# A change to a kernel

A Trainium2 kernel in raw Bass. Each change is traced through the code before it is run; then its result is given, and at the end why.

## The inputs

The reference program's inputs, by name, type and shape:

~~~text
x: float32 [6250, 256]
src: int32 [200000]
dst: int32 [200000]
L0_gnn_W: float32 [256, 256]
L0_gnn_att_src: float32 [4, 64]
L0_gnn_att_dst: float32 [4, 64]
L0_gnn_bias: float32 [256]
L0_mix_w_qkv: float32 [256, 768]
L0_mix_b_qkv: float32 [768]
L0_mix_kln_g: float32 [32]
L0_mix_kln_b: float32 [32]
L0_mix_vln_g: float32 [32]
L0_mix_vln_b: float32 [32]
L0_mix_w1: float32 [256, 256]
L0_mix_b1: float32 [256]
L0_mix_w2: float32 [256, 256]
L0_mix_b2: float32 [256]
L0_ffn_gamma: float32 [256]
L0_ffn_beta: float32 [256]
L0_ffn_Wr: float32 [256, 8]
L0_ffn_br: float32 [8]
L0_ffn_W1: float32 [8, 256, 512]
L0_ffn_b1: float32 [8, 512]
L0_ffn_W2: float32 [8, 512, 256]
L0_ffn_b2: float32 [8, 256]
~~~

## The kernel

This version passes the check below. Parts that the changes do not touch are left out, as marked.

~~~python
import math
from contextlib import ExitStack, contextmanager
import concourse.bass as bass
from concourse import mybir
P = 128
F32 = mybir.dt.float32
I32 = mybir.dt.int32
BF16 = mybir.dt.bfloat16
U32 = mybir.dt.uint32
ALU = mybir.AluOpType
ACT = mybir.ActivationFunctionType
AX_X = mybir.AxisListType.X
EPS = 1e-5
SLOPE = 0.2
HEADS = 4
MH = 8
GB = 4
CHUNK = 7
# ... lines 19 to 21 left out
EG = 8
GE = EG * P
RING = 4
# ... lines 25 to 33 left out
def gps_layer(nc, x, src, dst, gnn_W, att_src, att_dst, gnn_bias, w_qkv, b_qkv, kln_g, kln_b, vln_g, vln_b,
              w1, b1, w2, b2, gamma, beta, Wr, br, W1, fb1, W2, fb2, out):
    N, D = x.shape
    E = src.shape[0]
    NT = -(-N // P)
    TAIL = N - (NT - 1) * P
    FULL = NT - 1
    NSB = -(-E // SB)
    PAD = (NSB + 1) * SB - E
# ... lines 43 to 48 stand in the diff
    EXT = HW_ + 2 * HEADS
    KT = D // P
    HC = D // MH
    NE, _, H = W1.shape
    HK = H // P
    CHUNKS = NT // CHUNK
# ... lines 55 to 65 left out
    node_table = nc.dram_tensor("node_table", (NT * P, HW_), F32).ap()
# ... lines 67 to 74 left out
    SETS = tuple(zip((FULL,) + tuple(c - 1 for c in CUTS), CUTS + (1,)))
# ... lines 76 to 78 left out
    mix_at, route_at, table_at, final_at = {}, {}, [], {}
# ... lines 80 to 99 left out
    job_at, job_step, mix_number, last_job = {}, {}, {}, []
    for t in range(FULL, -1, -1):
        mix_number[t] = len(job_step)
        job_at[mix_at[t]] = (len(job_step), "mix", t, 0)
# ... lines 104 to 120 left out
    tiles_in = [range(hi, lo - 1, -1) for hi, lo in SETS]
# ... lines 122 to 126 left out
    for f, t in enumerate(others + list(tiles_in[-1])):
        if f < IN_LOOP:
            final_at[t] = job_step[last_job[0]] + 6 + f
        elif f < len(others):
            final_at[t] = after_gathers + (f - IN_LOOP) // TAIL_RATE
        else:
# ... lines 133 to 139 stand in the diff
        return [n for n in range(f) if spot_of(n) == spot_of(f)]
    turn_number = {}
    for s in range(STEPS):
# ... lines 143 to 152 left out
    with ExitStack() as ctx:
        def sem(name):
            return ctx.enter_context(nc.semaphore(name))
        def sb(name, shape, dt=F32, c=ctx):
            return c.enter_context(nc.sbuf_tensor(name, shape, dt))
        ident = sb("ident", [P, P])
        node_ids = sb("node_ids", [P, NT])
        iota8 = sb("iota8", [P, NE])
        ones_all = sb("ones_all", [P, P])
        eps_col = sb("eps_col", [P, 1])
# ... lines 163 to 167 left out
        acc = sb("acc", [P, NT + 1, HW_])
        minus_id = sb("minus_id", [P, 1])
        smax = sb("smax", [P, 2 * HEADS + 1])
        smax_all = sb("smax_all", [P, 2 * HEADS + 1])
# ... lines 172 to 196 left out
        W2_f = sb("W2_f", [P, NE, HK, D], c=edge_life)
        in_W1 = lambda lo, n: W1_f[:].rearrange("p e k n -> p (e k n)")[:, lo:lo + n]
# ... lines 199 to 217 left out
        scale_x, shift_x, rstd_x = (xin[:, 1, v * NT:(v + 1) * NT] for v in range(3))
        w1_c = in_W2(6656, KT * D).rearrange("p (k n) -> p k n", k=KT)
        slot_ids = in_W2(6528, P)
        raw = in_W1(7168, NT * 2 * HEADS).rearrange("p (t a) -> p t a", t=NT)
        psA = [ctx.enter_context(nc.psum_tensor(f"psA{q}", [P, 512], F32)) for q in range(2)]
        psB = [ctx.enter_context(nc.psum_tensor(f"psB{q}", [P, 512], F32)) for q in range(2)]
        psC = [ctx.enter_context(nc.psum_tensor(f"psC{q}", [P, 512], F32)) for q in range(2)]
        psD = [ctx.enter_context(nc.psum_tensor(f"psD{q}", [P, 512], F32)) for q in range(2)]
# ... lines 226 to 358 left out
        with phase() as (ph, sem):
            pad = lambda n: sb(n, [1, GT * P], c=ph)
            W_ext = sb("W_ext", [P, KT, HW_], c=ph)
# ... lines 362 to 365 left out
            mv_x = sb("mv_x", [P, NT, 2], c=ph)
            std_x = sb("std_x", [P, NT], c=ph)
# ... lines 368 to 371 left out
            local = sb("local", [P, GT, GE], BF16, c=ph)
            slot_i = sb("slot_i", [P, GT, GE], I32, c=ph)
# ... lines 374 to 383 stand in the diff
            first_diag = in_W2(5248, 2 * GT * P).rearrange("p (w k n) -> p w k n", w=2, k=GT)
# ... lines 385 to 390 left out
            tile_i = sb("tile_i", [1, GT * P], I32, c=ph)
# ... lines 392 to 398 stand in the diff
            x_in = [sem(f"x_in{c}") for c in range(CHUNKS)]
            xT_out = [sem(f"xT_out{v}") for v in range(6)]
# ... lines 401 to 408 stand in the diff
            rows_summed, rows_centred, qkv_summed, qkv_centred, w1_summed = (sem(n) for n in (
                "rows_summed", "rows_centred", "qkv_summed", "qkv_centred", "w1_summed"))
# ... lines 411 to 419 left out
            smax_ready, smin_ready, smax_spread, span_ready, over_ready, any_ready = (sem(n) for n in (
                "smax_ready", "smin_ready", "smax_spread", "span_ready", "over_ready", "any_ready"))
            turn_banks = (psC[0], psC[1], psD[0], psD[1])
# ... lines 423 to 445 stand in the diff
                        lo, hi = (k * P + a) * GE, (k * P + b) * GE
                        sp.dma_start(dst_g[a:b, k], dst[lo:hi].rearrange("(p e) -> p e", e=GE)).then_inc(dst_in, 16)
                        sp.dma_start(last_g[a:b, k:k + 1], dst[lo:hi].rearrange("(p e) -> p e", e=GE)[:, GE - 1:GE],
# ... lines 449 to 494 stand in the diff
                            act.wait_ge(xT_out[t % 6], 16 * (t // 6))
                            act.wait_ge(h_done, t - 5)
# ... lines 497 to 513 stand in the diff
                            act.dma_start(to, frm).then_inc(loads_done, 16)
                        if t == 1:
                            act.dma_start(wqkv_s[:], w_qkv.rearrange("(k p) n -> p k n", p=P)).then_inc(qkv_in, 16)
                        if t == 2:
                            act.dma_start(bqkv_b, b_qkv.partition_broadcast(P)).then_inc(qkv_in, 16)
# ... lines 519 to 521 left out
                        if t == 2 * CHUNK:
# ... lines 523 to 540 stand in the diff
                            last = pe.transpose(psA[t % 2][:, k * P:(k + 1) * P], acc[:, t, k * P:(k + 1) * P], ident[:])
                        last.then_inc(turned, 1)
                    def node_row(t):
                        pe.wait_ge(xT_ready, t + 1)
                        if t >= 2:
                            pe.wait_ge(h_copied, t - 1)
# ... lines 547 to 549 left out
                    def column_sums(bank, cols, weights):
                        for k in range(KT):
                            last = pe.matmul(bank[:, cols], ones_all[:], weights(k), start=(k == 0), stop=(k == KT - 1))
# ... lines 553 to 559 stand in the diff
                        pe.wait_ge(loads_done, 16 * len(LOADS))
                        pe.wait_ge(slot_taken, 4)
                        column_sums(psC[1], slice(0, D), lambda k: w1_s[:, k]).then_inc(w1_summed, 1)
# ... lines 563 to 581 left out
                    def turn_queries():
# ... lines 583 to 593 left out
                        for w in range(4):
# ... lines 595 to 606 stand in the diff
                            turn(t + 2)
# ... lines 608 to 616 left out
                        if t == 41:
# ... lines 618 to 643 stand in the diff
                        for k in range(KT):
                            centred(wqkv_s[:, k, 0:2 * D], psC[0][:, 0:2 * D]).then_inc(qkv_centred, 1)
                            centred(wqkv_s[:, k, 2 * D:3 * D], psD[0][:, 0:D]).then_inc(qkv_centred, 1)
                    def mix_weights():
                        dve.wait_ge(w1_summed, 1)
                        for k in range(KT):
# ... lines 650 to 664 stand in the diff
                                last = dve.tensor_reduce(W_ext[:, k, D + HEADS * w:D + HEADS * (w + 1)],
                                                         att_prod[:, k].rearrange("p (h c) -> p h c", h=HEADS), AX_X, ALU.add)
                            last.then_inc(att_cols_ready, 1)
# ... lines 668 to 766 left out
                    def query_columns():
                        dve.wait_ge(wq_turned, 1)
                        for hf in range(KT):
                            dve.tensor_copy(wqT[:, hf], psC[hf][:, 0:D])
                        dve.wait_ge(bq_turned, 1)
                        dve.wait_ge(cols_done, 1)
# ... lines 773 to 794 stand in the diff
                    for t in range(NT):
# ... lines 796 to 806 stand in the diff
                        if t == 4:
# ... lines 808 to 850 left out
                            query_columns()
# ... lines 852 to 865 stand in the diff
                    dve.tensor_scalar(over[:, HEADS:2 * HEADS], smax_all[0:1, 0:HEADS], MAX_TOP, None, ALU.is_gt).then_inc(over_ready, 1)
                    dve.tensor_scalar(over[:, 2 * HEADS:3 * HEADS], smax_all[0:1, 0:HEADS], -MAX_TOP, None, ALU.is_lt).then_inc(over_ready, 1)
                    dve.wait_ge(beyond_ready, 4)
                    dve.tensor_tensor(over[:, 3 * HEADS:3 * HEADS + 2], late_two[:], smax_all[0:1, 2 * HEADS:].broadcast_to([1, 2]), ALU.max).then_inc(over_ready, 1)
# ... lines 870 to 873 left out
        with phase() as (ph, loop_sem):
            def sem(name):
                return loop_sem("loop_" + name)
            rows_g = sb("rows_g", [P, RING, EG, HW_], c=ph)
# ... lines 878 to 882 left out
            base = W2_f[:, 0]
# ... lines 884 to 892 left out
            after = sb("after_f", [P, P], c=ph)
# ... lines 894 to 953 left out
            scratch = psD[0][:, 2 * P:2 * P + D]
            down_at, logits_at, count_at, total_at = slice(0, D), slice(D, D + NE), slice(D + 16, D + 16 + NE), slice(D + 32, D + 32 + NE)
            gathered = [sem(f"gathered{r}") for r in range(RING)]
# ... lines 957 to 962 left out
            up_done, hb_ready, gelu_done, h_turned, hT_ready, down_done, ys_ready = (sem("j_" + n) for n in (
# ... lines 964 to 972 left out
            den_ready, gat_ready, x1_ready, mv_ready, std_ready, xd_ready = (sem("r_" + n) for n in (
# ... lines 974 to 978 left out
            ex_ready, share_ready, w_ready = sem("r_ex_ready"), sem("r_share_ready"), sem("r_w_ready")
# ... lines 980 to 989 stand in the diff
# ... lines 990 to 992 left out
            def small_writes(s):
                return (sum(1 for n in job_step if job_step[n] + 2 < s), sum(1 for t in route_at if route_at[t] + 3 < s),
                        sum(1 for t in route_at if t and route_at[t] + 4 < s), sum(1 for at in table_at if at - 1 < s))
# ... lines 996 to 1007 left out
            with nc.Block() as block:
                @block.sync
                def _(sp):
# ... lines 1011 to 1098 left out
                    with sp.If(general_value(sp) == 0):
# ... lines 1100 to 1105 left out
                        for s in range(STEPS + LAG):
# ... lines 1107 to 1149 left out
                                    fills(x)
# ... lines 1151 to 1157 stand in the diff
                        sp.wait_ge(y0_out, 16)
                        for v in range(2 + TAIL_SPOTS):
                            sp.wait_ge(y_out[v], 16 * sum(1 for f in range(len(final_at)) if spot_of(f) == v))
                @block.gpsimd
                def _(pool):
                    def gather(s):
                        g, r = NG - 1 - s, s % RING
# ... lines 1165 to 1171 stand in the diff
                    def scatter(t):
# ... lines 1173 to 1181 left out
                    def collect(t):
# ... lines 1183 to 1189 left out
                        for c in range(2):
                            pool.indirect_dma_start(out=final_home(f)[0][0:rows, c], out_offset=None, in_=set_dram[x],
# ... lines 1192 to 1201 stand in the diff
                            for t in range(FULL, 0, -1):
# ... lines 1203 to 1208 left out
                def _(dve):
# ... lines 1210 to 1214 left out
                    def picks(s):
# ... lines 1216 to 1218 left out
                        dve.tensor_tensor(pick_e[:, r], ids_here.unsqueeze(1).broadcast_to([P, EG, P]),
                                          slot_all[:, g].unsqueeze(2).broadcast_to([P, EG, P]), ALU.is_equal).then_inc(pick_e_ready, 1)
                    def weights(s):
                        r = s % RING
                        dve.wait_ge(picked, s + 1)
                        if s >= 1:
# ... lines 1225 to 1231 stand in the diff
                        dve.tensor_tensor(p_both[:], rows_g[:, r, :, D:HW_], whole, ALU.mult).then_inc(p_both_ready, 1)
# ... lines 1233 to 1235 left out
                        dve.tensor_reduce(p_here, p_both[:].rearrange("p j (a h) -> p j h a", a=2), AX_X, ALU.max).then_inc(p_ready, 1)
# ... lines 1237 to 1271 left out
                    def small_written(s):
                        downs, routed, counts, tables = small_writes(s)
# ... lines 1274 to 1281 left out
                    def result(n, kind, a, k):
# ... lines 1283 to 1285 left out
                        if kind == "mix":
                            rows = tile_rows(a)
                            dve.wait_ge(lifted, n + 1)
                            dve.tensor_tensor(ys[0:rows, u], ps_small[0:rows, down_at], base[0:rows, n % 4], ALU.add).then_inc(ys_ready, 1)
                        if kind == "block":
                            dve.tensor_tensor(ys[:, u], ps_small[:, down_at], bias_row[:, n % 4, H:], ALU.add).then_inc(ys_ready, 1)
                        if kind == "dense":
                            dve.wait_ge(w_ready, 1)
# ... lines 1294 to 1300 stand in the diff
                    def denominators(t):
                        i, rows = route_number(t), tile_rows(t)
                        dve.wait_ge(added, 2 * min(route_at[t], NG))
# ... lines 1304 to 1468 left out
                    def kv_normed(e):
# ... lines 1470 to 1473 left out
                        dve.reciprocal(kvrstd[0:rows, 0:n], kvstd[0:rows, 0:n]).then_inc(kv_inv, 1)
                        dve.wait_ge(kv_inv, e + 1)
                        then(kv_both(dve, rows, n))
                        kv_scaled(dve, rows, 2 * (e % 2), n).then_inc(kv_kn, 1)
# ... lines 1478 to 1483 stand in the diff
                        dve.memset(hid[:, 0:D], 0.0).then_inc(consts_ready, 1)
                        dve.memset(seen[:], 0.0).then_inc(consts_ready, 1)
                        dve.memset(full_at[:], 0.0).then_inc(consts_ready, 1)
                        dve.memset(gaps[:], 0.0)
                        dve.memset(places[:], 0)
                        dve.memset(pads[:], 0.0)
# ... lines 1490 to 1496 stand in the diff
                            if s < NG:
                                weights(s)
# ... lines 1499 to 1548 left out
                            if route_at[0] + 5 == s:
# ... lines 1550 to 1556 stand in the diff
                    def node_picks(s):
                        r = s % AHEAD
                        act.wait_ge(local_in[r], 16 * (s // AHEAD + 1))
                        act.activation(local_row[:, r], local_row[:, r], ACT.Abs, bias=minus_id[:]).then_inc(away_ready, 1)
# ... lines 1561 to 1602 left out
                    def root(t):
                        i, rows = route_number(t), tile_rows(t)
                        act.wait_ge(mv_ready, i + 1)
                        act.activation(std_r[0:rows], mv_r[0:rows, 1:2], ACT.Sqrt, bias=eps_sq[0:rows], scale=1.0 + EPS).then_inc(std_ready, 1)
# ... lines 1607 to 1613 left out
                    def exponentials(x):
                        hi, lo = (0, 0) if x == len(SETS) else SETS[x]
                        act.wait_ge(x1_first, 16 * FIRST_KEPT)
                        act.wait_ge(gap_ready, route_number(lo) + 1)
                        act.activation(ex[:, lo:hi + 1], gaps[:, lo:hi + 1], ACT.Exp).then_inc(ex_ready, 1)
# ... lines 1619 to 1677 left out
                def _(pe):
# ... lines 1679 to 1740 left out
                    def turn_h(n, kind, a, k):
# ... lines 1742 to 1745 left out
                        for c in range(parts):
                            last = pe.transpose(ps_hT[:, c * P:c * P + rows], hid[0:rows, c * P:(c + 1) * P], ident[0:rows, 0:rows])
# ... lines 1748 to 1754 stand in the diff
                        if counts > small_writes(s - 1)[2]:
# ... lines 1756 to 1758 left out
                    def down(n, kind, a, k):
# ... lines 1760 to 1768 left out
                        if kind == "block":
                            e = experts.pop(n)
                            if first_block[a] + k == 0:
                                pe.wait_ge(weights_2, 32)
# ... lines 1773 to 1780 stand in the diff
                        pe.wait_ge(xd_ready, i + 1)
# ... lines 1782 to 1861 left out
        def sem(name):
            return nc.alloc_semaphore(name)
# ... lines 1864 to 2186 left out
                    dve.tensor_tensor(at, at, psB[0][:, 0:AW].unsqueeze(1), ALU.add).then_inc(g["added"], 1)
# ... lines 2188 to 2235 left out
            after = sb("after", [P, P], c=ph)
# ... lines 2237 to 2253 left out
            both = sb("both", [P, 2, NE], c=ph)
# ... lines 2255 to 2278 left out
            f = {n: sem("f_" + n) for n in names}
            f_set, f_tri, totals_done, blk_chain, blk_ready, fill_ready, fills_out, empty_out, blk_out, blk_in = (
                sem("f_" + n) for n in "set tri totals_done blk_chain blk_ready fill_ready fills_out empty_out blk_out blk_in".split())
# ... lines 2282 to 2328 left out
                def moments(k, from_, from_ready):
                    def step(i, q, rows, it):
                        dve.wait_ge(from_ready, i + 1)
                        dve.sem_inc(dve_gate, 1)
                        dve.bn_stats(stats[0:rows, q], from_(i, q, rows)).then_inc(ln_stats[k], 1)
                    return step
                def mean_variance(k):
                    def step(i, q, rows, it):
                        dve.wait_ge(ln_stats[k], i + 1)
                        dve.sem_inc(dve_gate, 1)
                        dve.bn_aggr(mv[0:rows, q], stats[0:rows, q]).then_inc(ln_mv[k], 1)
                    return step
# ... lines 2341 to 2835 left out
~~~

## The check

Each version is built for the chip and then run in the instruction-level simulator with its race detector on. The run must end, and the outputs must be finite and agree with the reference within bounds. A version can fail by a data race, a semaphore race, a deadlock, NaN or inf, wrong values, a read of memory that it has not written, or a refusal by the build. The simulator fills memory that was never written with NaN and refuses most reads of bytes that still belong to an earlier tile.

## Change 1, to the kernel above

~~~diff
--- before.py
+++ after.py
@@ -43,6 +43,7 @@
     NG = -(-E // GE)
     FG = E // GE
     GT = -(-NG // P)
+    LAST_COLS = -(-(E - FG * GE) // P)
     C = D // HEADS
     HW_ = D + 2 * HEADS
     AW = D + HEADS
@@ -133,7 +134,8 @@
             final_at[t] = job_step[last_job[-1]] + 4 + (f - len(others)) // TAIL_RATE
     final_number = {t: f for f, t in enumerate(final_at)}
     assert job_step[last_job[0]] + 6 + IN_LOOP < after_gathers and job_step[last_job[-2]] + 6 <= after_gathers
-    STEPS = max(max(job_at) + 5, max(final_at.values()) + 4)
+    sum_at = {t: final_at[t] + (4 if t in tiles_in[-1] else 2) for t in final_at}
+    STEPS = max(max(job_at) + 5, max(sum_at.values()) + 2)
     def spot_of(f):
         return f % 2 if f < IN_LOOP else 2 + (f - IN_LOOP) % TAIL_SPOTS
     def before_it(f):
@@ -374,10 +376,10 @@
             src_f = in_W1(0, GT * GE).rearrange("p (k e) -> p k e", k=GT)
             slot_f = in_W1(2048, GT * GE).rearrange("p (k e) -> p k e", k=GT)
             falls = in_W1(4096, GT * GE).rearrange("p (k e) -> p k e", k=GT)[:, :, 0:GE - 1]
-            att_b = in_W1(6144, 2 * D).rearrange("p (w n) -> p w n", w=2)
+            att_row = in_W1(6144, 2 * D)[0:1]
             att_prod = in_W1(6656, KT * D).rearrange("p (k n) -> p k n", k=KT)
             wq_c = att_prod
-            bq_c = att_b[0:1, 0]
+            bq_c = att_row[:, 0:D]
             wkv_sum = in_W1(7568, KT * MH * 2).rearrange("p (k h s) -> p k h s", k=KT, s=2)
             bkv_sum = in_W1(7600, MH * 2).rearrange("p (h s) -> p h s", s=2)
             ln_rows = in_W1(7616, 4 * P)[0:1].rearrange("p (w j c) -> p w j c", w=4, c=HC)
@@ -392,7 +394,10 @@
             last_i = sb("last_i", [1, GT * P], I32, c=ph)
             reach = sb("reach", [P, GT], c=ph)
             bad = sb("bad", [P, 4, GT], c=ph)
-            smin = sb("smin", [P, HEADS], c=ph)
+            max_part = sb("max_part", [P, 2, HEADS], c=ph)
+            min_part = sb("min_part", [P, 2, HEADS], c=ph)
+            tops = sb("tops", [2 * HEADS + 1, 1], c=ph)
+            top_diag = sb("top_diag", [2 * HEADS + 1, 2 * HEADS + 1], c=ph)
             span = sb("span", [1, HEADS], c=ph)
             over = sb("over", [1, 3 * HEADS + 2], c=ph)
             any_over = sb("any_over", [1, 1], c=ph)
@@ -401,8 +406,11 @@
             table_out, local_out = sem("table_out"), sem("local_out")
             groups_set, dst_in, src_in, last_in = sem("groups_set"), sem("t_dst_in"), sem("t_src_in"), sem("last_in")
             att_in, qkv_in, loads_done = sem("att_in"), sem("qkv_in"), sem("loads_done")
-            consts_set, ident_zero, ones_set, tail_zero, mask_zero, prep_set = (sem(n) for n in (
-                "consts_set", "ident_zero", "ones_set", "tail_zero", "mask_zero", "prep_set"))
+            consts_set, ones_set, tail_zero, mask_zero, ids_ready, row_ids_ready, eps_set = (sem(n) for n in (
+                "consts_set", "ones_set", "tail_zero", "mask_zero", "ids_ready", "row_ids_ready", "eps_set"))
+            x_first, att_row_in, att_spread, att_summed = (sem(n) for n in ("x_first", "att_row_in", "att_spread", "att_summed"))
+            tops_turned, tops_ready, top_diag_ready, partial_ready, last_max_ready = (sem(n) for n in (
+                "tops_turned", "tops_ready", "top_diag_ready", "partial_ready", "last_max_ready"))
             stats_ready, mv_ready, std_ready, rstd_ready, ident_set, turned, xT_ready, h_done, h_copied, raw_kept, exps_ready = (sem(n) for n in (
                 "stats_ready", "mv_ready", "std_ready", "rstd_ready", "ident_set", "turned", "xT_ready", "h_done", "h_copied", "raw_kept", "exps_ready"))
             att_prod_ready, att_cols_ready, limits_set, bound_set = (sem(n) for n in ("att_prod_ready", "att_cols_ready", "limits_set", "bound_set"))
@@ -423,23 +431,30 @@
             counts = (P, NG - P)
             group_rows = ((0, P, 0), (0, (FG - P) // 32 * 32, 1), ((FG - P) // 32 * 32, FG - P, 1))
             chunk = lambda c: slice(c * CHUNK, (c + 1) * CHUNK)
+            PIECES = [(c * CHUNK, (c + 1) * CHUNK) for c in range(CHUNKS - 1)] + [((CHUNKS - 1) * CHUNK, NT - 3), (NT - 3, NT)]
+            SPREADS = [(0, 2), (2, CHUNK)] + [(c * CHUNK, (c + 1) * CHUNK) for c in range(1, CHUNKS)]
+            spread_of = lambda t: next(n for n, (lo, hi) in enumerate(SPREADS) if lo <= t < hi)
+            piece = lambda n: slice(*PIECES[n])
             raw_at = {15: 0, 17: 1, 30: 2, 32: 3, 36: 4, 43: 5}
-            rows_weighed = {20: (0, 1), 37: (2, 3, 4), 44: (5,)}
+            rows_weighed = {20: (0, 1), 37: (2, 3, 4), 44: (5,), 47: (6,)}
             with nc.Block() as block:
                 @block.sync
                 def _(sp):
                     def load_x(c):
                         lo, hi = c * CHUNK, min((c + 1) * CHUNK, FULL)
+                        if c == 0:
+                            sp.dma_start(acc[:, 0:2, 0:D], x[0:2 * P].rearrange("(t p) n -> p t n", p=P)).then_inc(x_first, 16)
+                            lo = 2
                         sp.dma_start(acc[:, lo:hi, 0:D], x[lo * P:hi * P].rearrange("(t p) n -> p t n", p=P)).then_inc(x_in[c], 16)
                         if hi == FULL:
                             sp.wait_ge(tail_zero, 1)
                             sp.dma_start(acc[0:TAIL, FULL, 0:D], x[FULL * P:N]).then_inc(x_in[c], 16)
-                    def keep_rows(c):
-                        sp.wait_ge(exps_ready, 2 * (c + 1))
-                        sp.dma_start(node_table[c * CHUNK * P:(c + 1) * CHUNK * P].rearrange("(t p) n -> p t n", p=P),
-                                     acc[:, chunk(c), 0:HW_]).then_inc(table_out, 16)
+                    def keep_rows(n):
+                        lo, hi = PIECES[n]
+                        sp.wait_ge(exps_ready, 2 * (n + 1))
+                        sp.dma_start(node_table[lo * P:hi * P].rearrange("(t p) n -> p t n", p=P),
+                                     acc[:, lo:hi, 0:HW_]).then_inc(table_out, 16)
                     load_x(0)
-                    load_x(1)
                     sp.wait_ge(groups_set, 3)
                     at = FG - P
                     for a, b, k in group_rows:
@@ -449,46 +464,40 @@
                                      allow_slow_non_contiguous=True).then_inc(last_in, 16)
                     sp.dma_start(dst_g[at:at + 1, 1, 0:E - FG * GE], dst[FG * GE:E].unsqueeze(0)).then_inc(dst_in, 16)
                     sp.dma_start(last_g[at:at + 1, 1:2], dst[E - 1:E].unsqueeze(0)).then_inc(last_in, 16)
-                    for c in range(2, CHUNKS):
+                    for c in range(1, 4):
                         load_x(c)
                     for a, b, k in group_rows:
                         lo, hi = (k * P + a) * GE, (k * P + b) * GE
                         sp.dma_start(src_g[a:b, k], src[lo:hi].rearrange("(p e) -> p e", e=GE)).then_inc(src_in, 16)
                     sp.dma_start(src_g[at:at + 1, 1, 0:E - FG * GE], src[FG * GE:E].unsqueeze(0)).then_inc(src_in, 16)
+                    for c in range(4, CHUNKS):
+                        load_x(c)
                     sp.wait_ge(local_ready, GT)
                     sp.dma_start(local_dram.rearrange("(k p) e -> p k e", p=P), local[:]).then_inc(local_out, 16)
-                    for c in range(CHUNKS):
-                        keep_rows(c)
-                    sp.wait_ge(table_out, 16 * CHUNKS)
+                    for n in range(len(PIECES)):
+                        keep_rows(n)
+                    sp.wait_ge(table_out, 16 * len(PIECES))
                     for v in range(6):
                         sp.wait_ge(xT_out[v], 16 * len(range(v, NT, 6)))
                     sp.wait_ge(local_out, 16)
                 @block.gpsimd
                 def _(pool):
-                    pool.memset(ident[:], 0.0).then_inc(ident_zero, 1)
                     pool.memset(dst_g[:, 1], PADDED).then_inc(groups_set, 1)
                     pool.memset(src_g[:, 1], 0).then_inc(groups_set, 1)
                     pool.memset(last_g[:], 0).then_inc(groups_set, 1)
                     pool.memset(limits[:], 1.0e9).then_inc(limits_set, 1)
-                    pool.wait_ge(ident_zero, 1)
-                    pool.affine_select(out=ident[:], in_=ident[:], compare_op=ALU.not_equal, fill=1.0, base=0,
-                                       pattern=[[-1, P]], channel_multiplier=1).then_inc(ident_set, 1)
-                    for ids, step, mult in ((node_ids[:], P, 1), (slot_ids, 1, 0), (iota8[:], 1, 0)):
-                        pool.iota(ids, pattern=[[step, ids.shape[1]]], base=0, channel_multiplier=mult,
-                                  allow_small_or_imprecise_dtypes=True).then_inc(consts_set, 1)
                     pool.wait_ge(limits_set, 1)
                     for g in bounds:
                         pool.memset(limits[:, g:g + 1], float(bounds[g])).then_inc(bound_set, 1)
                     for t in range(NT):
                         pool.wait_ge(xT_ready, t + 1)
                         pool.dma_start(xT_dram[t], xT6[:, t % 6]).then_inc(xT_out[t % 6], 16)
-                    pool.wait_ge(smax_ready, 3)
-                    pool.partition_all_reduce(smax_all[:], smax[:], P, bass.bass_isa.ReduceOp.max).then_inc(smax_spread, 1)
                 @block.scalar
                 def _(act):
                     def root(c):
-                        act.wait_ge(mv_ready, CHUNK * (c + 1))
-                        act.activation(std_x[:, chunk(c)], mv_x[:, chunk(c), 1], ACT.Sqrt, bias=eps_col[:]).then_inc(std_ready, 1)
+                        lo, hi = SPREADS[c]
+                        act.wait_ge(mv_ready, hi)
+                        act.activation(std_x[:, lo:hi], mv_x[:, lo:hi, 1], ACT.Sqrt, bias=eps_col[:]).then_inc(std_ready, 1)
                     def turn(t):
                         act.wait_ge(turned, t + 1)
                         if t >= 6:
@@ -497,17 +506,19 @@
                         act.activation(xT6[:, t % 6], psA[t % 2][:, 0:KT * P].rearrange("p (k n) -> p k n", k=KT), ACT.Copy).then_inc(xT_ready, 1)
                     def node_row(t):
                         act.wait_ge(h_done, t + 1)
-                        act.wait_ge(rstd_ready, t // CHUNK + 1)
+                        act.wait_ge(rstd_ready, spread_of(t) + 1)
                         act.activation(acc[:, t, 0:HW_], psB[t % 2][:, 0:HW_], ACT.Copy, scale=rstd_x[:, t:t + 1]).then_inc(h_copied, 1)
-                    def exponentials(c):
-                        act.wait_ge(raw_kept, c + 1)
-                        act.activation(acc[:, chunk(c), D:D + HEADS], raw[:, chunk(c), 0:HEADS], ACT.Exp).then_inc(exps_ready, 1)
-                        act.activation(acc[:, chunk(c), D + HEADS:HW_], raw[:, chunk(c), 0:HEADS], ACT.Exp, scale=SLOPE).then_inc(exps_ready, 1)
+                    def exponentials(n):
+                        act.wait_ge(raw_kept, n + 1)
+                        act.activation(acc[:, piece(n), D:D + HEADS], raw[:, piece(n), 0:HEADS], ACT.Exp).then_inc(exps_ready, 1)
+                        act.activation(acc[:, piece(n), D + HEADS:HW_], raw[:, piece(n), 0:HEADS], ACT.Exp, scale=SLOPE).then_inc(exps_ready, 1)
+                    act.dma_start(W_ext[:, :, 0:D], gnn_W.rearrange("(k p) n -> p k n", p=P)).then_inc(att_in, 16)
                     for w, a in enumerate((att_src, att_dst)):
-                        act.dma_start(att_b[:, w], a.rearrange("h c -> (h c)").partition_broadcast(P)).then_inc(att_in, 16)
-                    act.dma_start(W_ext[:, :, 0:D], gnn_W.rearrange("(k p) n -> p k n", p=P)).then_inc(att_in, 16)
+                        act.dma_start(att_row[:, w * D:(w + 1) * D], a.rearrange("h c -> (h c)").unsqueeze(0)).then_inc(att_row_in, 16)
+                    act.wait_ge(eps_set, 1)
+                    root(0)
                     turn(0)
-                    root(0)
+                    root(1)
                     for t in range(NT):
                         if t < len(LOADS):
                             to, frm = LOADS[t]
@@ -523,18 +534,21 @@
                             act.wait_ge(slot_ready, 1)
                             act.activation(slot_f, slot_i[:], ACT.Copy).then_inc(floats_ready, 1)
                         if t % (CHUNK - 1) == 0 and 1 <= t // (CHUNK - 1) < CHUNKS:
-                            root(t // (CHUNK - 1))
+                            root(t // (CHUNK - 1) + 1)
                         for c in rows_weighed.get(t, ()):
                             exponentials(c)
                         if t + 1 < NT:
                             turn(t + 1)
                         node_row(t)
-                    exponentials(CHUNKS - 1)
+                    exponentials(len(PIECES) - 1)
                     act.wait_ge(loads_done, 16 * len(LOADS))
                 @block.tensor
                 def _(pe):
                     def turn(t):
-                        pe.wait_ge(x_in[t // CHUNK], 32 if t // CHUNK == CHUNKS - 1 else 16)
+                        if t < 2:
+                            pe.wait_ge(x_first, 16)
+                        else:
+                            pe.wait_ge(x_in[t // CHUNK], 32 if t // CHUNK == CHUNKS - 1 else 16)
                         if t >= 2:
                             pe.wait_ge(xT_ready, t - 1)
                         for k in range(KT):
@@ -553,7 +567,6 @@
                         return last
                     def sum_queries():
                         pe.wait_ge(qkv_in, 32)
-                        pe.wait_ge(rows_centred, KT)
                         column_sums(psC[0], slice(0, 2 * D), lambda k: wqkv_s[:, k, 0:2 * D])
                         column_sums(psD[0], slice(0, D), lambda k: wqkv_s[:, k, 2 * D:3 * D]).then_inc(qkv_summed, 1)
                     def sum_mix():
@@ -595,12 +608,18 @@
                             last = pe.matmul(psD[0][:, 2 + w:3 + w], ln_rows[:, w].rearrange("p j c -> p (j c)"), ones_all[0:1, 0:1], start=True, stop=True)
                         last.then_inc(cols_done, 1)
                     pe.wait_ge(ones_set, 1)
-                    pe.wait_ge(att_in, 48)
-                    column_sums(psD[0], slice(0, D), lambda k: W_ext[:, k, 0:D]).then_inc(rows_summed, 1)
+                    pe.wait_ge(ids_ready, 8)
+                    pe.matmul(psC[0][:, 0:P], slot_ids[0:1], ones_all[0:1], start=True, stop=True).then_inc(row_ids_ready, 1)
+                    pe.wait_ge(att_row_in, 32)
+                    pe.matmul(psC[1][:, 0:2 * D], ones_all[0:1], att_row, start=True, stop=True).then_inc(att_spread, 1)
                     pe.wait_ge(ident_set, 1)
                     turn(0)
                     turn(1)
+                    pe.wait_ge(att_in, 16)
+                    column_sums(psD[0], slice(0, D), lambda k: W_ext[:, k, 0:D]).then_inc(rows_summed, 1)
                     pe.wait_ge(att_cols_ready, 2)
+                    column_sums(psC[0], slice(0, 2 * HEADS), lambda k: W_ext[:, k, D:HW_]).then_inc(att_summed, 1)
+                    pe.wait_ge(rows_centred, 2 * KT)
                     for t in range(NT):
                         node_row(t)
                         if t + 2 < NT:
@@ -618,26 +637,35 @@
                             sum_mix()
                         if t == 45:
                             turn_queries()
+                    pe.wait_ge(smax_ready, 4)
+                    pe.transpose(psC[1][0:2 * HEADS + 1, 0:P], smax[:], ident[:]).then_inc(tops_turned, 1)
+                    pe.wait_ge(top_diag_ready, 1)
+                    pe.matmul(psC[1][:, P:P + 2 * HEADS + 1], ones_all[0:2 * HEADS + 1], top_diag[:], start=True, stop=True).then_inc(smax_spread, 1)
                 @block.vector
                 def _(dve):
                     def moments(t):
-                        dve.wait_ge(x_in[t // CHUNK], 32 if t // CHUNK == CHUNKS - 1 else 16)
+                        if t < 2:
+                            dve.wait_ge(x_first, 16)
+                        else:
+                            dve.wait_ge(x_in[t // CHUNK], 32 if t // CHUNK == CHUNKS - 1 else 16)
                         dve.bn_stats(stats_x[:, t], acc[:, t, 0:D]).then_inc(stats_ready, 1)
                     def mean_variance(t):
                         dve.wait_ge(stats_ready, t + 1)
                         dve.sem_inc(dve_gate, 1)
                         dve.bn_aggr(mv_x[:, t], stats_x[:, t]).then_inc(mv_ready, 1)
                     def inverse_deviations(c):
+                        lo, hi = SPREADS[c]
                         dve.wait_ge(std_ready, c + 1)
-                        dve.reciprocal(rstd_x[:, chunk(c)], std_x[:, chunk(c)]).then_inc(rstd_ready, 1)
+                        dve.reciprocal(rstd_x[:, lo:hi], std_x[:, lo:hi]).then_inc(rstd_ready, 1)
                     def centred(weights, sums):
                         return dve.scalar_tensor_tensor(out=weights, in0=sums, scalar=-1.0 / D, in1=weights, op0=ALU.mult, op1=ALU.add)
                     def rows_weights():
-                        dve.wait_ge(att_in, 48)
                         dve.wait_ge(rows_summed, 1)
                         for k in range(KT):
                             centred(W_ext[:, k, 0:D], psD[0][:, 0:D]).then_inc(rows_centred, 1)
-                        dve.wait_ge(rows_centred, KT)
+                        dve.wait_ge(att_summed, 1)
+                        for k in range(KT):
+                            centred(W_ext[:, k, D:HW_], psC[0][:, 0:2 * HEADS]).then_inc(rows_centred, 1)
                     def all_queries():
                         dve.wait_ge(qkv_in, 32)
                         dve.wait_ge(qkv_summed, 1)
@@ -650,15 +678,16 @@
                             last = dve.scalar_tensor_tensor(out=w1_c[:, k], in0=psC[1][:, 0:D], scalar=-1.0 / D, in1=w1_s[:, k],
                                                             op0=ALU.mult, op1=ALU.add)
                         last.then_inc(w1_centred, 1)
-                    def keep_raw(c):
-                        dve.wait_ge(h_copied, CHUNK * (c + 1))
-                        dve.tensor_copy(raw[:, chunk(c)], acc[:, chunk(c), D:HW_]).then_inc(raw_kept, 1)
+                    def keep_raw(n):
+                        dve.wait_ge(h_copied, PIECES[n][1])
+                        dve.tensor_copy(raw[:, piece(n)], acc[:, piece(n), D:HW_]).then_inc(raw_kept, 1)
                     def attention_columns():
-                        dve.wait_ge(att_in, 48)
+                        dve.wait_ge(att_in, 16)
+                        dve.wait_ge(att_spread, 1)
                         for w in range(2):
                             if w:
                                 dve.wait_ge(att_cols_ready, 1)
-                            dve.tensor_tensor(att_prod, W_ext[:, :, 0:D], att_b[:, w].unsqueeze(1).broadcast_to([P, KT, D]),
+                            dve.tensor_tensor(att_prod, W_ext[:, :, 0:D], psC[1][:, w * D:(w + 1) * D].unsqueeze(1).broadcast_to([P, KT, D]),
                                               ALU.mult).then_inc(att_prod_ready, 1)
                             dve.wait_ge(att_prod_ready, w + 1)
                             for k in range(KT):
@@ -773,22 +802,37 @@
                         dve.tensor_copy(bq_col, psD[0][:, 0:KT])
                         dve.tensor_copy(ln_cols[:, 0:3], psD[0][:, 2:5])
                         dve.tensor_scalar(ln_cols[:, 3:4], psD[0][:, 5:6], float(N), None, ALU.mult)
+                    dve.memset(slot_ids[:, 0:1], 0.0).then_inc(ids_ready, 1)
+                    dve.memset(ones_all[:], 1.0).then_inc(ones_set, 1)
+                    dve.memset(eps_col[:], EPS).then_inc(eps_set, 1)
+                    for n in range(P.bit_length() - 1):
+                        dve.wait_ge(ids_ready, n + 1)
+                        dve.tensor_scalar(slot_ids[:, 1 << n:2 << n], slot_ids[:, 0:1 << n], float(1 << n), None, ALU.add).then_inc(ids_ready, 1)
                     dve.memset(acc[:, NT - 1:NT + 1], 0.0).then_inc(tail_zero, 1)
-                    dve.memset(ones_all[:], 1.0).then_inc(ones_set, 1)
-                    dve.memset(eps_col[:], EPS)
+                    dve.wait_ge(ids_ready, P.bit_length())
+                    dve.wait_ge(row_ids_ready, 1)
+                    dve.tensor_tensor(ident[:], slot_ids, psC[0][:, 0:P], ALU.is_equal).then_inc(ident_set, 1)
+                    dve.scalar_tensor_tensor(out=node_ids[:], in0=slot_ids[:, 0:NT], scalar=float(P), in1=psC[0][:, 0:NT],
+                                             op0=ALU.mult, op1=ALU.add).then_inc(consts_set, 1)
+                    dve.tensor_copy(iota8[:], slot_ids[:, 0:NE]).then_inc(consts_set, 1)
+                    for t in range(2):
+                        moments(t)
+                    for t in range(2):
+                        mean_variance(t)
+                    inverse_deviations(0)
+                    attention_columns()
+                    rows_weights()
                     dve.memset(head_mask, 0.0).then_inc(mask_zero, 1)
                     dve.memset(head_of, 0.0).then_inc(mask_zero, 1)
+                    for t in range(2, CHUNK):
+                        moments(t)
+                    for t in range(2, CHUNK):
+                        mean_variance(t)
                     dve.wait_ge(mask_zero, 2)
                     for j in range(P // HC):
                         dve.memset(head_mask[HC * j:HC * (j + 1), HC * j:HC * (j + 1)], 1.0 / N)
                         dve.memset(head_of[HC * j:HC * (j + 1), j:j + 1], 1.0)
-                    rows_weights()
-                    attention_columns()
-                    for t in range(CHUNK):
-                        moments(t)
-                    for t in range(CHUNK):
-                        mean_variance(t)
-                    inverse_deviations(0)
+                    inverse_deviations(1)
                     for t in range(CHUNK, 2 * CHUNK):
                         moments(t)
                         mean_variance(t)
@@ -796,11 +840,11 @@
                         if t + 2 * CHUNK < NT:
                             moments(t + 2 * CHUNK)
                         if t % (CHUNK - 1) == 1 and 1 <= t // (CHUNK - 1) < CHUNKS:
-                            inverse_deviations(t // (CHUNK - 1))
+                            inverse_deviations(t // (CHUNK - 1) + 1)
                         if t + 2 * CHUNK < NT:
                             mean_variance(t + 2 * CHUNK)
                         if t == 3:
-                            dve.wait_ge(consts_set, 3)
+                            dve.wait_ge(consts_set, 2)
                             dve.tensor_scalar(minus_id[:], node_ids[:, 0:1], -1.0, None, ALU.mult)
                         if t in raw_at:
                             keep_raw(raw_at[t])
@@ -852,14 +896,29 @@
                         if t == 47:
                             dve.tensor_scalar(scale_x, rstd_x[:], 1.0, None, ALU.add)
                             dve.scalar_tensor_tensor(out=shift_x, in0=mv_x[:, :, 0], scalar=-1.0, in1=rstd_x[:], op0=ALU.mult, op1=ALU.mult)
-                    keep_raw(CHUNKS - 1)
-                    dve.wait_ge(raw_kept, CHUNKS)
-                    a_src = raw[:, :, 0:HEADS].rearrange("p t h -> p h t")
-                    dve.tensor_reduce(smax[:, 0:HEADS], a_src, AX_X, ALU.max).then_inc(smax_ready, 1)
-                    dve.tensor_reduce(smin[:], a_src, AX_X, ALU.min).then_inc(smin_ready, 1)
-                    dve.wait_ge(smin_ready, 1)
-                    dve.tensor_scalar(smax[:, HEADS:2 * HEADS], smin[:], -1.0, None, ALU.mult).then_inc(smax_ready, 1)
+                    def source_scores(n):
+                        return raw[:, n, 0:HEADS].rearrange("p t h -> p h t")
+                    keep_raw(len(PIECES) - 2)
+                    dve.wait_ge(raw_kept, len(PIECES) - 1)
+                    most = slice(0, PIECES[-2][1])
+                    dve.tensor_reduce(max_part[:, 0], source_scores(most), AX_X, ALU.max).then_inc(partial_ready, 1)
+                    dve.tensor_reduce(min_part[:, 0], source_scores(most), AX_X, ALU.min).then_inc(partial_ready, 1)
+                    keep_raw(len(PIECES) - 1)
+                    dve.wait_ge(raw_kept, len(PIECES))
+                    dve.tensor_reduce(max_part[:, 1], source_scores(piece(len(PIECES) - 1)), AX_X, ALU.max).then_inc(partial_ready, 1)
+                    dve.tensor_reduce(min_part[:, 1], source_scores(piece(len(PIECES) - 1)), AX_X, ALU.min).then_inc(partial_ready, 1)
+                    dve.wait_ge(partial_ready, 4)
+                    dve.tensor_tensor(smax[:, 0:HEADS], max_part[:, 0], max_part[:, 1], ALU.max).then_inc(smax_ready, 1)
+                    dve.tensor_tensor(min_part[:, 0], min_part[:, 0], min_part[:, 1], ALU.min).then_inc(smax_ready, 1)
+                    dve.wait_ge(smax_ready, 3)
+                    dve.tensor_scalar(smax[:, HEADS:2 * HEADS], min_part[:, 0], -1.0, None, ALU.mult).then_inc(smax_ready, 1)
+                    dve.wait_ge(tops_turned, 1)
+                    dve.tensor_reduce(tops[:], psC[1][0:2 * HEADS + 1, 0:P], AX_X, ALU.max).then_inc(tops_ready, 1)
+                    dve.wait_ge(tops_ready, 1)
+                    dve.tensor_scalar(top_diag[:], ident[0:2 * HEADS + 1, 0:2 * HEADS + 1], tops[:, 0:1], None, ALU.mult).then_inc(top_diag_ready, 1)
                     dve.wait_ge(smax_spread, 1)
+                    dve.tensor_copy(smax_all[:], psC[1][:, P:P + 2 * HEADS + 1]).then_inc(last_max_ready, 1)
+                    dve.wait_ge(last_max_ready, 1)
                     dve.tensor_tensor(span[:, 0:HEADS], smax_all[0:1, 0:HEADS], smax_all[0:1, HEADS:2 * HEADS], ALU.add).then_inc(span_ready, 1)
                     dve.wait_ge(span_ready, 1)
                     dve.tensor_scalar(over[:, 0:HEADS], span[:], MAX_SPAN, None, ALU.is_gt).then_inc(over_ready, 1)
@@ -980,10 +1039,12 @@
             rows_in, x1_in, y_out = ([sem(f"{n}{u}") for u in range(2 + TAIL_SPOTS)] for n in ("rows_in", "x1_in", "y_out"))
             zero_out, relocated, cols_in = sem("zero_out"), sem("relocated"), sem("hidden_cols_in")
             y_ready, y0_ready, y0_out = sem("y_ready"), sem("y0_ready"), sem("y0_out")
-            dve_chain, consts_ready, after_ones, after_ready, weights_f, weights_2 = (sem("f_" + n) for n in (
-                "dve_chain", "consts_ready", "after_ones", "after_ready", "weights", "weights_2"))
+            dve_chain, consts_ready, after_ready, weights_f, weights_2 = (sem("f_" + n) for n in (
+                "dve_chain", "consts_ready", "after_ready", "weights", "weights_2"))
             def hidden_of(a):
                 return hidT if a % 2 == 0 else hid[:].rearrange("p (c n) -> p c n", c=HK)
+            def down_bank(a):
+                return (ps_small, ps_sum[0])[a % 2]
             def hidden_bank(a):
                 return (ps_up, ps_hT)[a % 2]
             def tile_rows(t):
@@ -1151,7 +1212,7 @@
                             for t in final_at:
                                 if final_at[t] == c and t >= SETS[0][1]:
                                     x1_again(t)
-                                if final_at[t] + 3 == c:
+                                if sum_at[t] + 1 == c:
                                     give(t)
                         sp.wait_ge(y0_ready, NE)
                         sp.dma_start(out[0:P], y_tile0).then_inc(y0_out, 16)
@@ -1165,7 +1226,7 @@
                         if s >= RING:
                             pool.wait_ge(summed, s - RING + 1)
                         pool.sem_inc(pool_gate, 1)
-                        for j in range(EG):
+                        for j in range(LAST_COLS if s == 0 else EG):
                             pool.indirect_dma_start(out=rows_g[:, r, j], out_offset=None, in_=node_table,
                                                     in_offset=bass.IndirectOffsetOnAxis(ap=src_all[:, g, j:j + 1], axis=0)
                                                     ).then_inc(gathered[r], 16)
@@ -1192,10 +1253,6 @@
                                                     in_offset=bass.IndirectOffsetOnAxis(ap=places[0:rows, t, c:c + 1], axis=0)
                                                     ).then_inc(rows_in[spot_of(f)], 16)
                     with pool.If(general_value(pool) == 0):
-                        pool.memset(after[:], 1.0).then_inc(after_ones, 1)
-                        pool.wait_ge(after_ones, 1)
-                        pool.affine_select(out=after[:], in_=after[:], compare_op=ALU.is_gt, fill=0.0, base=0,
-                                           pattern=[[1, P]], channel_multiplier=-1).then_inc(after_ready, 1)
                         for s in range(STEPS + RING):
                             if s < NG:
                                 gather(s)
@@ -1225,7 +1282,7 @@
                             dve.wait_ge(p_both_ready, s)
                         dve.tensor_reduce(whole, ps_pick[:, 0:EG * 6 * HEADS].rearrange("p (j k a) -> p j a k", j=EG, k=3), AX_X,
                                           ALU.add).then_inc(whole_ready, 1)
-                        dve.wait_ge(gathered[r], 16 * EG * (s // RING + 1))
+                        dve.wait_ge(gathered[r], 16 * (EG * (s // RING + 1) - (EG - LAST_COLS if r == 0 else 0)))
                         dve.wait_ge(whole_ready, s + 1)
                         if s >= 1:
                             dve.wait_ge(p_ready, s)
@@ -1294,7 +1351,7 @@
                             dve.wait_ge(bias_in[n % 4], 32 * bias_count[n] - 16 * (a // 4 + 1))
                             if a >= 1:
                                 dve.wait_ge(y0_ready, a)
-                            dve.tensor_tensor(scratch, ps_small[:, down_at], bias_row[:, n % 4, H:], ALU.add).then_inc(ys_ready, 1)
+                            dve.tensor_tensor(scratch, down_bank(a)[:, down_at], bias_row[:, n % 4, H:], ALU.add).then_inc(ys_ready, 1)
                             dve.wait_ge(ys_ready, n + 1)
                             dve.scalar_tensor_tensor(out=y_tile0, in0=scratch, scalar=w_all[:, a:a + 1], in1=acc[:, 0, 0:D] if a == 0 else y_tile0,
                                                      op0=ALU.mult, op1=ALU.add).then_inc(y0_ready, 1)
@@ -1478,6 +1535,8 @@
                     with dve.If(general_value(dve) == 0):
                         dve.memset(window[:, WINDOWS - 1], 0.0).then_inc(no_rows_set, 1)
                         node_factors()
+                        dve.memset(rows_g[:, 0, LAST_COLS:EG], 0.0).then_inc(ids_set, 1)
+                        dve.tensor_scalar(after[:], slot_ids, node_ids[:, 0:1], None, ALU.is_gt).then_inc(after_ready, 1)
                         dve.tensor_copy(ids_here, slot_ids).then_inc(ids_set, 1)
                         dve.memset(ps_kv[:, 0:2 * P + 16], 0.0).then_inc(kv_zero, 1)
                         dve.memset(eps_sq[:], EPS * EPS).then_inc(consts_ready, 1)
@@ -1490,7 +1549,7 @@
                         dve.memset(begin[:], 0.0)
                         then(dve.tensor_scalar(region[:], iota8[:], float(REGION), None, ALU.mult))
                         then(dve.tensor_copy(full_at[:], region[:]))
-                        dve.wait_ge(ids_set, 1)
+                        dve.wait_ge(ids_set, 2)
                         dve.wait_ge(consts_ready, 4)
                         picks(0)
                         for s in range(STEPS):
@@ -1550,7 +1609,7 @@
                                 shares(len(SETS))
                                 dense_shares()
                             for t in final_at:
-                                if final_at[t] + 2 == s:
+                                if sum_at[t] == s:
                                     combine(t)
                 @block.scalar
                 def _(act):
@@ -1748,7 +1807,7 @@
                         last.then_inc(h_turned, 1)
                     def small_free(s):
                         downs, routed, counts, tables = small_writes(s)
-                        if downs > small_writes(s - 1)[0]:
+                        if small_writes(s - 1)[0] < downs <= n_dense:
                             pe.wait_ge(ys_ready, downs)
                         if routed > small_writes(s - 1)[1]:
                             pe.wait_ge(logit_ready, routed)
@@ -1773,8 +1832,12 @@
                             for c in range(HK):
                                 last = pe.matmul(ps_small[:, down_at], hidT[:, c], W2_f[:, bass.ds(e, 1), c], start=(c == 0), stop=(c == HK - 1))
                         if kind == "dense":
+                            if a == 1:
+                                pe.wait_ge(added, 2 * NG)
+                            if a >= 2:
+                                pe.wait_ge(ys_ready, n - 1)
                             for c in range(HK):
-                                last = pe.matmul(ps_small[:, down_at], hidden_of(a)[:, c], W2_f[:, a, c], start=(c == 0), stop=(c == HK - 1))
+                                last = pe.matmul(down_bank(a)[:, down_at], hidden_of(a)[:, c], W2_f[:, a, c], start=(c == 0), stop=(c == HK - 1))
                         last.then_inc(down_done, 1)
                     def turn_tile(t):
                         i, rows = route_number(t), tile_rows(t)
~~~

### Trace

1. Hunks, in order.
- LAST_COLS: columns of the partial edge group.
- sum_at replaces `final_at[t] + 2`; STEPS follows it.
- att_row: one partition in place of the broadcast att_b; bq_c aliases it.
- smin goes; max_part, min_part, tops, top_diag arrive.
- Semaphores: ident_zero and prep_set go; ids_ready, row_ids_ready, eps_set, x_first, att_row_in, att_spread, att_summed, tops_*, partial_ready, last_max_ready arrive.
- PIECES and SPREADS; x loads reordered; keep_rows per piece.
- Pool loses ident, the iotas and the all-reduce; DVE and PE build them through psC[0] and psC[1].
- Attention columns are built before centring and centred separately.
- Loop phase: down_bank over ps_small and ps_sum[0]; gather(0) shortened; `after` built on DVE; ids_set counts 2; combine and give use sum_at; small_free limited by n_dense.

2. Constants. att_prod has KT*D columns from 6656 and raw starts at 7168, so KT*D = 512 fits D = 256, KT = 2. HEADS = 4, HW_ = 264. `t == 47`, `raw_at` and `max 7 chunks` fit NT = 49, CHUNKS = 7. att_row fills 512 columns, exactly one PSUM bank.

3. Ids. The memset gives ids_ready 1; `range(P.bit_length() - 1)` is 7 trips, total 8. Trip n waits n+1 and writes columns 2^n to 2^(n+1); trip 0 writes column 1 = 0+1, trip 3 writes 8..15, trip 6 writes 64..127. PE waits 8 and ones_set. `slot_ids[0:1]` as stationary against ones gives psC[0][p, n] = p. ident is then n == p, and node_ids = 128n + p. iota8 copies 0..7. `ident` and `node_ids` each have one PSUM input, which the Trainium skill's PSUM page allows VectorE. Any wait in the left-out lines is not visible.

4. Could PE overwrite psC[0] while ident or node_ids still reads it? PE's next printed write is the att_summed sum, after `pe.wait_ge(att_cols_ready, 2)`, an increment on later DVE instructions. The VectorE page says that each op drains before the next starts, so those earlier reads have ended. No conflict.

5. Attention values. Two row DMAs give att_row_in 32, which PE awaits. `ones_all[0:1]` against att_row copies the row to all partitions of psC[1]. DVE waits att_in 16 and att_spread 1, then multiplies uncentred W_ext. Is the result still the same? Columns W·a minus 1/D times their sum over all rows equal centred W times a, since centring subtracts a column mean over D rows and is linear. `column_sums(psC[0], slice(0, 2 * HEADS), ...)` supplies that sum. rows_centred reaches 2 + 2 = 4 = 2*KT, the new PE wait. psD[0] is summed from W_ext before centring, because centring waits rows_summed.

6. Is there a start-up cycle? PE: ids, att row, turn(0), turn(1), sums, att_cols_ready, rows_centred. turn(0) and turn(1) need only x_first and ident_set. DVE: ident, moments 0..1, inverse_deviations(0), which needs std_ready 1. ACT's root(0) comes before turn(0) and needs mv_ready 2 and eps_set, both already issued. ACT's root(1) waits mv_ready 7; DVE reaches it after rows_weights, which needs PE only up to att_summed, and PE has awaited nothing from ACT by then but the DMAs that ACT issues before its first wait. SP issues load_x(0) without a wait. No cycle.

7. Spreads. SPREADS are (0,2), (2,7), (7,14), ..., (42,49), eight in all. ACT t = 6 does root(2) with mv_ready 14, which DVE has before its loop; t = 36 does root(7) with 49, from DVE trip 34. DVE t = 7 does inverse_deviations(2); t = 37 the last. node_row(7) waits rstd_ready 3, node_row(48) waits 8. All are produced. The head_mask memsets moved later; rstd_ready 2 follows them on DVE, and PE inherits it through h_copied before trip 45.

8. Pieces. 0..5 are whole chunks, 6 is (42,46), 7 is (46,49). ACT at t = 47 runs exponentials(6), needing raw_kept 7. DVE gives that after its loop, from h_copied 46, and ACT has issued 47 node rows by then. Could DVE's last trips wait on ACT's t = 47? PE's turn_queries at t = 45 lies after turn(47), which ACT copies at t = 46, so printed dependences are met. The rest of trips 45 to 48 is left out. SP waits exps_ready 2(n+1) up to 16 and table_out 128 for eight pieces.

9. Extremes. partial_ready gets 2 + 2 = 4. smax_ready: the old total of 3 was two printed increments plus one in left-out lines; now three printed plus that one. DVE's wait for 3 precedes its own last increment, so it demands max, min and the hidden one. PE waits 4. The transpose gives [9,128] in psC[1]; the reduce gives tops[9,1]; ident times tops is diagonal; ones of 9 rows times it gives tops[j] on every partition. Each hop has its semaphore, so PE's second write to psC[1] follows DVE's read of it. smax_all is copied and awaited before span.

10. Gather. s = 0 is g = NG-1, fetching LAST_COLS columns; DVE zeroes the rest of ring slot 0 and waits `ids_set, 2`. At s = 0 the count is 16*LAST_COLS; at s = 4 it is 16*(8 + LAST_COLS), matching LAST_COLS + 8 DMAs; slots 1 to 3 are unchanged. gather(4) rewrites slot 0 only after summed 1. Dropping columns assumes edge j*P + p in column j; the transposes that fill src_all are left out. Under that layout all dropped edges are padded, and zero rows stay finite.

11. `after`: slot_ids > node_ids[:, 0] is column > partition, the same triangle as `[[1, P]]` with multiplier -1. Both inputs start at partition 0. after_ready still gets 1. Could W2 be loaded over slot_ids after ids_set 1? The memset now supplies that 1; a loader's wait is left out. The DVE wait was raised to 2.

12. Dense jobs. a = 0 uses ps_small, a = 1 ps_sum[0], a = 2 ps_small. a = 1 waits added 2*NG, so every edge sum has been read. a = 2 is job n with ys_ready n-1, which is the result of job n-2, the bank's last reader; a = 7 reads alike. For a = 0, small_free still waits when downs first reaches n_dense, if n_dense is the number of the first dense job and jobs advance one per step; its definition is left out.

13. Could another PE write to ps_small meet DVE's read of a dense result, now that small_free skips those waits? Logits and counts share the bank. Tile 0 is last in `range(FULL, -1, -1)` and its counts are excluded by `if t`; the exact step of its logits against dense down is left out, so this stays open rather than shown.

14. Final order. Only tiles of the last set move, by two steps, and they are last in final_number, so combine order stays. STEPS is at least sum_at + 2, so give at sum_at + 1 runs. x1_again on SP applies to `t >= SETS[0][1]`, the first set, so a later give of a last-set tile does not block it.

15. Weighing. No printed line fails. The riskiest new access is the ps_sum[0] write by dense jobs, closed by `pe.wait_ge(added, 2 * NG)` and `pe.wait_ge(ys_ready, n - 1)`. Remaining doubt lies in ps_small's skipped waits, a race if anywhere. The forecast is a pass.

Verdict before the run: it passes the check (chance of passing: 71 in 100).

### Result

The version passed the check. It also gave the right result on a Trainium2 chip.

## Why change 1 passed

A near version failed with a data race:

~~~text
PsumBankConflict: PSUM bank conflict (core 0): PE WRITE(psD0) and the earlier DVE READ(psD0) both use PSUM bank 6, partitions 0-31, and nothing orders them: the earlier instruction is DVE instruction #27 and engine PE is only synchronized with DVE instructions through #25.
[cut]
~~~

From that version to this one:

~~~diff
--- before.py
+++ after.py
@@ -619,5 +619,5 @@
                     column_sums(psD[0], slice(0, D), lambda k: W_ext[:, k, 0:D]).then_inc(rows_summed, 1)
                     pe.wait_ge(att_cols_ready, 2)
-                    column_sums(psD[0], slice(D, HW_), lambda k: W_ext[:, k, D:HW_]).then_inc(att_summed, 1)
+                    column_sums(psC[0], slice(0, 2 * HEADS), lambda k: W_ext[:, k, D:HW_]).then_inc(att_summed, 1)
                     pe.wait_ge(rows_centred, 2 * KT)
                     for t in range(NT):
@@ -666,5 +666,5 @@
                         dve.wait_ge(att_summed, 1)
                         for k in range(KT):
-                            centred(W_ext[:, k, D:HW_], psD[0][:, D:HW_]).then_inc(rows_centred, 1)
+                            centred(W_ext[:, k, D:HW_], psC[0][:, 0:2 * HEADS]).then_inc(rows_centred, 1)
                     def all_queries():
                         dve.wait_ge(qkv_in, 32)
~~~

The easiest place to break is the new PE sum of the attention columns. DVE runs `attention_columns()`, whose last reduce raises `att_cols_ready` to 2, then `rows_weights()`, which reads `psD[0][:, 0:D]` twice. PE waits only for `pe.wait_ge(att_cols_ready, 2)`, so those two reads may still be running when the sum starts.

The near version put the sum in `psD[0]` at `slice(D, HW_)`. Its message says PE is synchronized with DVE only through #25 while the read is #27, both in PSUM bank 6. Counting the printed DVE instructions from the memset of `slot_ids`, without waits and `sem_inc`, #25 is the reduce that raises `att_cols_ready` to 2 and #27 is the second centring read. Disjoint columns do not help: the Trainium skill's PSUM page makes the unit bank and quadrant, and the message agrees.

Here the line is `column_sums(psC[0], slice(0, 2 * HEADS), ...)`. The earlier printed DVE reads of `psC[0]`, for `ident` and `node_ids`, precede the reduce on DVE, so `att_cols_ready` covers them. The next DVE read of that bank waits for `att_summed`, and `pe.wait_ge(rows_centred, 2 * KT)` holds later PE work until all four centrings are done. That the near version also harms a chip is not run.

The trace in hindsight. Steps 4 and 5 decided it, but only in part. They tested `psC[0]` against earlier reads and never asked about the `psD[0]` reads that run beside the new sum, which is why the bank matters; step 15 named `ps_sum[0]` as riskiest instead.

Step 4 is false in "each op drains before the next starts": the Trainium skill's VectorE page says an op that is not held starts earlier. The order comes from the wait on `att_cols_ready`, raised later in DVE's queue.

The pass shows the checker met no race at step 13's skipped `ps_small` waits. Steps 9, 10, 11 and 12 also rested partly on left-out lines.

To carry over. When a new matmul is given spare columns of a PSUM bank, check that its wait covers every other engine's read of that bank and quadrant, disjoint columns included.
